# A change to a kernel

A Trainium2 kernel in raw Bass. Each change is traced through the code before it is run; then its result is given, and at the end why.

## The inputs

From the reference program:

~~~python
kernel_name = 'mk_adaln_ffn_d1_seqx_r8_534d3f'
~~~

The reference program's inputs, by name, type and shape:

~~~text
x: float32 [128, 32, 512]
cond_512: float32 [128, 64]
L0_cond_weights: float32 [4, 32, 32, 3]
L0_cond_biases: float32 [4, 32]
L0_cond_mod_w: float32 [4, 32, 64]
L0_cond_mod_b: float32 [4, 32]
L0_ffn_gate_w: float32 [16, 512]
L0_ffn_bias: float32 [16]
L0_ffn_Wg: float32 [16, 256, 512]
L0_ffn_Wu: float32 [16, 256, 512]
L0_ffn_Wd: float32 [16, 512, 256]
L0_ffn_Sg: float32 [256, 512]
L0_ffn_Su: float32 [256, 512]
L0_ffn_Sd: float32 [512, 256]
~~~

## The kernel

This version passes the check below. Parts that the changes do not touch are left out, as marked.

~~~python
from contextlib import ExitStack
import concourse.bass as bass
from concourse import mybir
P = 128
F32 = mybir.dt.float32
F32R = mybir.dt.float32r
BF16 = mybir.dt.bfloat16
I32 = mybir.dt.int32
U32 = mybir.dt.uint32
# ... lines 10 to 16 stand in the diff
    E, _, HC, I2 = Wup.shape
    I, H = I2 // 2, HC * P
    TOPK = 4
    T = B * C
    G = T // P
    NB = P // C
    IC = I // P
    JOB = 2 * P
    MAXJOBS = T // JOB
    assert 2 * MAXJOBS == T // P
    COLS = T // P
    PAD = 2 * P
# ... lines 29 to 38 stand in the diff
    BK = (1 / 8, 3 / 8, 3 / 8, 1 / 8)
    UPK = tuple(2 * b for b in BK)
    R = 4
    ROUNDS = G // R - 1
    LAST = R * ROUNDS
    assert G % R == 0 and R % 2 == 0
    x_rows = x.rearrange("b c l -> (b c) l")
    h_rows = nc.dram_tensor("h_rows", [T + PAD, H], F32, kind="Internal").ap()
    lists = nc.dram_tensor("lists", [P * E * COLS, 2], F32, kind="Internal").ap()
    with ExitStack() as ctx:
        def sb(name, shape, dt=F32):
            return ctx.enter_context(nc.sbuf_tensor(name, shape, dt))
        def sem(name):
            return ctx.enter_context(nc.semaphore(name))
        bank = [ctx.enter_context(nc.psum_tensor(f"bank{i}", [P, 512], F32)) for i in range(8)]
# ... lines 54 to 64 left out
        mats = sb("mats", [P, NT + 4, C])
        wsq = sb("wsq", [P, NL, C, K])
        big = sb("big", [P, NM + 4, Q, C])
        cwt = [sb("cwt_hi", [P, NM, P], F32R), sb("cwt_lo", [P, NM, P], F32R)]
        wsqt = sb("wsqt", [P, NL, P])
        modwt = sb("modwt", [SD, NL, NB, C])
        styt = sb("styt", [SD, B])
        modb = sb("modb", [P, NL])
        cbias = sb("cbias", [P, NL])
        s = sb("s", [P, NL, B])
        s2 = sb("s2", [P, NL, B])
        dv = sb("dv", [P, NL, B])
        d = sb("d", [P, NL, B])
# ... lines 78 to 84 stand in the diff
        gwt = sb("gwt", [P, HC, 2, E], F32R)
        all_lists = sb("all_lists", [P, E * COLS, 2])
        zrow = sb("zrow", [P, H])
        wraw = sb("wraw", [P, HC, 2 * I])
# ... lines 89 to 102 stand in the diff
        hrow = sb("hrow", [P, 2, NB, L // Q])
        orow = sb("orow", [P, 2, L])
        xt = [sb("xt_hi", [P, 2, HC, P], F32R), sb("xt_lo", [P, 2, HC, P], F32R)]
        sg = sb("sg", [P, 2, I])
# ... lines 107 to 131 left out
        before = sb("before", [P, E + 1, E])
# ... lines 133 to 139 left out
        first = sb("first", [P, E + 1])
# ... lines 141 to 148 left out
        sid_next = sb("sid_next", [P, 2], I32)
        xg = sb("xg", [P, 2, H])
        yb = sb("yb", [P, 2, H])
# ... lines 152 to 158 stand in the diff
                 "o_ready h_written0 h_written1 o_written0 o_written1 scattered scattered0 scattered1 "
                 "lists_loaded count_done table_ready ids_ready logit_ready "
                 "gather_id b_gathered0 b_gathered1 b_xt_t b_xt_hi b_xt_lo b_gate b_up b_sg b_z b_zt_hi b_zt_lo "
                 "b_down b_y scatter_id b_added0 b_added1 landed_pool landed_act landed_dve landed_pe landed_sp").split()
        S = {n: sem(n) for n in names}
        LANDS = {nc.gpsimd.engine: "pool", nc.scalar.engine: "act", nc.vector.engine: "dve", nc.tensor.engine: "pe"}
        def land(eng):
            eng.sem_inc(S[f"landed_{LANDS[eng.engine]}"], 1)
        def hi_passes(pe, dst, terms):
            for n, (lhs, rhs, data_moves) in enumerate(terms):
                for a in range(2):
                    r = pe.matmul(dst, lhs[a if data_moves else 0], rhs[0 if data_moves else a],
                                  start=n == 0 and a == 0, stop=False)
            return r
        def lo_passes(pe, dst, terms, last=True):
            for n, (lhs, rhs, data_moves) in enumerate(terms):
                r = pe.matmul(dst, lhs[0 if data_moves else 1], rhs[1 if data_moves else 0],
                              start=False, stop=last and n == len(terms) - 1)
            return r
# ... lines 178 to 180 left out
        def routed(eng, first_job, other_jobs):
# ... lines 182 to 184 left out
            with eng.Fori(0, turns) as p:
                first = eng.value_load(table[0:1, bass.ds(p * 2, 1), 2], min_val=0, max_val=JOBS)
                for u in range(2):
                    i = p * 2 + u
                    def one():
                        at = first_job(i, first, 1 - u)
                        end = eng.value_load(table[0:1, bass.ds(i, 1), 3], min_val=1, max_val=JOBS)
                        with eng.If(first + 1 < end):
                            other_jobs(first, end, at, 1 - u)
                        land(eng)
                        return end
                    if u == 0:
                        first = one()
# ... lines 198 to 212 stand in the diff
                            tap = TAP0[l] + Q * m - back
                            r = copy(big[rows, at + m, lo:hi, :], mats[rows, tap + lo:tap + hi])
            return r
        def of_matrices(src, at, m):
            return big[:, at:at + m].rearrange("p t q c -> p (t q c)") if src is None else bank[src][:, 0:m * P]
        def scored(g, u):
            if isinstance(g, int):
                return 1 if g > LAST else R if g >= R and g % R == 0 else 0
# ... lines 221 to 223 left out
        def _(sp):
            sp.dma_start(modwt[:], modT).then_inc(S["style_loaded"], 16)
            sp.dma_start(styt[:], styleT).then_inc(S["style_loaded"], 16)
# ... lines 227 to 237 stand in the diff
            sp.dma_start(h_rows[T:T + P, :], zrow[:]).then_inc(S["fill_written"], 16)
            sp.dma_start(lists.rearrange("(p n) w -> p n w", p=P), all_lists[:]).then_inc(S["fill_written"], 16)
            def stack(g):
# ... lines 241 to 255 stand in the diff
                        stack(g + 1)
# ... lines 257 to 263 stand in the diff
                    if tail < 1:
                        sp.dma_start(xbase[:, 1 - par, :], x_rows[bass.ds(P * (g + 1), P), :]).then_inc(S[f"base_loaded{1 - par}"], 16)
                if tail < 2:
                    sp.wait_ge(S["h_ready"], g + 1)
                    for q in range(Q):
                        sp.dma_start(h_rows[bass.ds(P * g, P), q * (L // Q):(q + 1) * (L // Q)].rearrange("(b c) w -> c b w", b=NB),
                                     hrow[C * q:C * q + C, par]).then_inc(S[f"h_written{par}"], 16)
            def load_expert(number):
                sp.dma_start(wraw[:], Wup[bass.ds(number, 1)].rearrange("a p c i -> p (a c) i")).then_inc(S["raw_loaded"], 16)
                sp.dma_start(wdraw[:], Wdn[bass.ds(number, 1)].rearrange("a p c h -> p (a c) h")).then_inc(S["raw_loaded"], 16)
# ... lines 274 to 283 left out
            sp.dma_start(xbase[:, 1, :], x_rows[P * (G - 1):P * G, :]).then_inc(S["base_loaded1"], 16)
            body(G - 1, 1, None, tail=1)
            body(G, 0, None, tail=2)
            sp.wait_ge(S["scattered"], 16 * TOPK * R * ROUNDS + 16)
            for par in range(2):
                sp.wait_ge(S[f"scattered{par}"], 16 * TOPK * (R // 2))
# ... lines 290 to 298 left out
        def _(pool):
# ... lines 300 to 313 left out
            assert PAD // P == 2
            for n in range(PAD // P):
                pool.dma_start(out[T + P * n:T + P * n + P, :], zrow[:]).then_inc(S[f"b_added{n}"], 16)
            def scatter(home, r, done):
                land(pool)
                for k in range(TOPK):
# ... lines 320 to 331 stand in the diff
                if r:
                    pool.wait_ge(S["x3_ready"], (LAST + r) * 4 + 4)
                    scatter(2, r, "scattered")
                pool.wait_ge(S["place_ready"], ROUNDS + r + 1)
# ... lines 336 to 338 left out
            pool.wait_ge(S["h_written0"], 16 * Q * (G // 2))
            pool.wait_ge(S["h_written1"], 16 * Q * (G // 2))
            def column(i):
                return pool.value_load(table[0:1, bass.ds(i, 1), 1], min_val=0, max_val=(E - 1) * COLS)
            def gather(u):
                pool.indirect_dma_start(out=xg[:, u, :], out_offset=None, in_=h_rows,
                                        in_offset=bass.IndirectOffsetOnAxis(ap=gid[:, u:u + 1], axis=0)).then_inc(S[f"b_gathered{u}"], 16)
# ... lines 346 to 349 left out
            pool.wait_ge(S["o_written0"], 16 * (G // 2))
            pool.wait_ge(S["o_written1"], 16 * (G // 2))
# ... lines 352 to 365 left out
            def job(j, here, ahead):
# ... lines 367 to 369 left out
                pool.tensor_copy(gid[:], all_ids[:, bass.ds(ahead, 2)]).then_inc(S["gather_id"], 1)
# ... lines 371 to 376 left out
                pool.tensor_copy(sid_next[:], all_ids[:, bass.ds(here, 2)]).then_inc(S["scatter_id"], 1)
            pool.tensor_copy(sid_next[:], pad_i[:]).then_inc(S["scatter_id"], 1)
            experts = pool.value_load(meta[0:1, 1:2], min_val=1, max_val=E)
            with pool.Fori(0, experts) as i:
                here, ahead = column(i), column(i + 1)
                first = pool.value_load(table[0:1, bass.ds(i, 1), 2], min_val=0, max_val=JOBS)
                last = pool.value_load(table[0:1, bass.ds(i, 1), 4], min_val=0, max_val=JOBS - 1)
                with pool.If(first < last):
                    with pool.Fori(first, last) as j:
                        at = in_lists((j - first) * 2 + here, 0, E * COLS - 4)
# ... lines 387 to 395 left out
        def _(act):
            def weights_hi(n, b, c):
                dst = wup[b][0][:, c, :] if c < HC else wdn[b][0][:, c - HC, :]
# ... lines 399 to 401 left out
                act.activation(dst, raw, ACT.Copy).then_inc(S["w_hi"], 1)
            for q in range(Q):
                act.dma_start(modb[C * q:C * q + C, :], mod_b.rearrange("l c -> c l"), allow_slow_non_contiguous=True).then_inc(S["bias_loaded"], 16)
                act.dma_start(cbias[C * q:C * q + C, :], cb.rearrange("l c -> c l"), allow_slow_non_contiguous=True).then_inc(S["bias_loaded"], 16)
            act.dma_start(biasrow[:], ebias.rearrange("(a e) -> a e", a=1).broadcast_to([P, E])).then_inc(S["bias_loaded"], 16)
            act.wait_ge(S["taps_ready"], 1)
            matrices(act, range(Q // 2, Q), lambda dst, src: act.activation(dst, src, ACT.Copy)).then_inc(S["mats_ready"], 1)
            for n, (src, at, m) in enumerate(MATRICES):
                act.wait_ge(S["diag_t"], n + 1) if src is not None else act.wait_ge(S["mats_ready"], 2)
# ... lines 411 to 419 stand in the diff
                                       bias=cB[:, l, bass.ds(g * NB + b, 1)])
                r.then_inc(done, 1)
            def layer0(g):
                act.wait_ge(S["l0_done"], g + 1)
# ... lines 424 to 431 stand in the diff
                if stage:
                    act.wait_ge(S["xt_t"], g)
                    act.activation(xt[0][:, 0].rearrange("p q (b c) -> p q b c", b=NB),
                                   bank[5][:].rearrange("p (b q c) -> p q b c", b=NB, q=Q), ACT.Copy).then_inc(S["xt_hi"], 1)
                if tail < 1:
                    layer0(g + 1)
                if tail < 2:
                    for ph in range(2):
                        act.wait_ge(S["l1_done"], g * 2 + (ph + 1))
                        if stage:
                            act.wait_ge(S["x2_ready"], g * 4 - 2 + 2 * ph)
# ... lines 443 to 445 left out
                if tail < 1 and not (early and g == G - 2):
                    act.wait_ge(S["l0_done"], g + 2)
# ... lines 448 to 453 left out
                for ph in range(2):
                    if ph == 1 and stage:
                        act.wait_ge(S["zt_t"], g)
                        act.activation(zt[0][:, 0].rearrange("p c t -> p (c t)"), bank[7][:, 0:I], ACT.Copy).then_inc(S["zt_hi"], 1)
                    if tail < 2:
                        act.wait_ge(S["l2_done"], g * 2 + (ph + 1))
                        if stage:
                            act.wait_ge(S["x3_ready"], g * 4 - 2 + 2 * ph)
# ... lines 462 to 464 left out
                many = scored(g, u)
                if many:
                    act.wait_ge(S["logit_ready"], g)
                    act.activation(sig[:, 0:many], logit[:, 0:many], ACT.Sigmoid).then_inc(S["sig_ready"], 1)
                if tail < 2:
                    act.wait_ge(S["l3_done"], g + 1)
                    if not (early and g < 2):
                        act.wait_ge(S[f"h_written{par}"], k[0] * (16 * Q))
# ... lines 473 to 475 left out
            act.wait_ge(S["s_ready"], 1)
            first_in(0, 0, 0)
            act.wait_ge(S["dem_psum"], 1)
            act.activation(dv[:].rearrange("p l g -> p (l g)"), bank[4][:, 0:NL * B], ACT.Sqrt,
                           scale=SCALE * SCALE, bias=epsb[:]).then_inc(S["sqrt_done"], 1)
            act.wait_ge(S["gate_loaded"], 16)
            act.activation(gwt[:, :, 0, :], gnat[:], ACT.Copy).then_inc(S["wts_hi"], 1)
            act.wait_ge(S["scales_ready"], 1)
# ... lines 484 to 487 left out
            act.wait_ge(S["scales_ready"], 2)
# ... lines 489 to 497 left out
            def turned_in(j, u):
                act.wait_ge(S["b_xt_t"], j * 2 + (u + 1))
                act.activation(xt[0][:, u].rearrange("p c t -> p (c t)"), bank[4 + u][:], ACT.Copy).then_inc(S["b_xt_hi"], 1)
            for u in range(2):
                turned_in(0, u)
            def job(j, ahead, b):
# ... lines 504 to 509 left out
                def z_in(c):
                    act.wait_ge(S["b_z"], j * 2 + (c + 1))
                    act.activation(zt[0][:, :, c, :], z[:, c, :].rearrange("p (u t) -> p u t", u=2), ACT.Copy).then_inc(S["b_zt_hi"], 1)
# ... lines 513 to 529 left out
        def _(dve):
            count = [0]
            def link(ins):
                ins.then_inc(S["dve_step"], 1)
                count[0] += 1
                dve.wait_ge(S["dve_step"], count[0])
            flat = lambda a: a.rearrange("p l i k -> p (l i) k")
            dve.memset(zrow[:], 0.0)
# ... lines 538 to 546 stand in the diff
            dve.wait_ge(S["iota_done"], 9)
            link(dve.memset(all_lists[:].rearrange("p n w -> p (n w)"), 0.0))
            dve.tensor_copy(all_lists[:, :, 0].rearrange("p (n a) -> p n a", a=2),
                            pad_i[:].rearrange("p (n a) -> p n a", n=1).broadcast_to([P, E * COLS // 2, 2]))
            link(dve.tensor_copy(iota_e[:], iota_ei[:]))
            dve.tensor_copy(tok[:], tok_i[:])
            dve.tensor_scalar(region[:], iota_e[:], float(T), None, ALU.mult)
            link(dve.tensor_scalar(thresh[:], iota_e[:], float(JOB), None, ALU.mult))
            link(dve.tensor_copy(iota_bf[:], iota_b[:]))
# ... lines 556 to 566 stand in the diff
            w = lambda l, k: wnat[:, l, :, k]
            plans = []
            for dd in range(-3, 3):
                plans.append((TAP0[1] + dd + 3, 1, [(UPK[q], dd + q) for q in range(4) if 0 <= dd + q < K]))
            for q in range(6):
                plans.append((TAP0[3] + q, 3, [(BK[q - m], m) for m in range(K) if 0 <= q - m < 4]))
            for n in range(K):
                for at, l, terms in plans:
                    if n < len(terms):
                        c, k = terms[n]
                        if n == 0:
                            r = dve.tensor_scalar(mats[:, at, :], w(l, k), c, None, ALU.mult)
                        else:
                            r = dve.scalar_tensor_tensor(out=mats[:, at, :], in0=w(l, k), scalar=c, in1=mats[:, at, :],
                                                         op0=ALU.mult, op1=ALU.add)
                link(r)
            link(dve.tensor_tensor(wsq[:].rearrange("p l i k -> p (l i k)"), wnat[:].rearrange("p l i k -> p (l i k)"),
                                   wnat[:].rearrange("p l i k -> p (l i k)"), ALU.mult))
            ins = dve.reduce_sum(mats[:, NT:NT + 4, :].rearrange("p l i -> p (l i)"), flat(wsq[:]), AX_X)
            link(ins)
            dve.memset(tsum[:], 0.0).then_inc(S["taps_ready"], 1)
            matrices(dve, range(Q // 2), dve.tensor_copy).then_inc(S["mats_ready"], 1)
            dve.wait_ge(S["s_psum"], 1)
# ... lines 590 to 607 stand in the diff
                return dve.reciprocal(d[:, l:l + 2].rearrange("p l g -> p (l g)"), dv[:, l:l + 2].rearrange("p l g -> p (l g)"))
# ... lines 609 to 617 stand in the diff
            dve.tensor_scalar(cA[:, 3, :], d[:, 3, :], SCALE, None, ALU.mult)
            dve.tensor_scalar(cB[:, 1, :], s[:, 2, :], cbias[:, 1:2], sum(UPK), ALU.mult, ALU.mult)
            dve.tensor_scalar(cB[:, 2, :], s[:, 3, :], cbias[:, 2:3], None, ALU.mult)
            dve.tensor_scalar(cB[:, 3, :], ones[:, 0:B], cbias[:, 3:4], None, ALU.mult)
            for q, w in ((0, 0), (Q - 1, 1)):
                rows = slice(C * q, C * q + C)
                r = dve.tensor_scalar(edge[rows, :, w], s[rows, 2, :], cbias[rows, 1:2], -UPK[0], ALU.mult, ALU.mult)
            link(r)
            dve.memset(tsum[:], 0.0).then_inc(S["scales_ready"], 1)
            dve.wait_ge(S["wts_hi"], len(MATRICES) + 1)
            dve.tensor_tensor(gwt[:, :, 1, :], gnat[:], gwt[:, :, 0, :].bitcast(F32), ALU.subtract).then_inc(S["wts_lo"], 1)
            def weights_lo(n, b, c):
                dst = wup[b][1][:, c, :] if c < HC else wdn[b][1][:, c - HC, :]
                hi = wup[b][0][:, c, :] if c < HC else wdn[b][0][:, c - HC, :]
                raw = wraw[:, c, :] if c < HC else wdraw[:, c - HC, :]
                dve.wait_ge(S["w_hi"], n * (HC + IC) + (c + 1))
                dve.tensor_tensor(dst, raw, hi.bitcast(F32), ALU.subtract).then_inc(S["w_lo"], 1)
            base = [count[0], 0, None]
            def step(ins):
# ... lines 637 to 648 stand in the diff
            across = lambda a, n: a.rearrange("p r (a e) -> p r a e", a=1).broadcast_to([P, a.shape[1], n, a.shape[2]])
            every = lambda a, n: a.rearrange("p (a e) -> p a e", a=1).broadcast_to([P, n, a.shape[1]])
            def choose(number, many):
                dve.wait_ge(S["sig_ready"], number)
                step(dve.tensor_tensor(sc[:, 0:many], sig[:, 0:many], every(biasrow[:], many), ALU.add))
                land(dve)
                for r in range(many):
                    ins = dve.max(top[:, r], sc[:, r])
                step(ins)
                dve.reduce_sum(tsum[:, 0:many], top[:, 0:many, 0:TOPK], AX_X)
                for r in range(many):
                    ins = dve.max_index(topi[:, r], top[:, r], sc[:, r])
                step(ins)
            def mark(home, scatters, many):
# ... lines 663 to 667 left out
                with nc.allow_low_precision(reason="zeros and ones"):
                    dve.reduce_sum(mask[:, 0:many], hot[:, 0:many].rearrange("p r k e -> p r e k"), AX_X).then_inc(S["mask_ready"], 1)
# ... lines 670 to 675 left out
            def settle(number, home, many):
# ... lines 677 to 691 left out
                dve.tensor_tensor(place[:, home, 0:many], lane_i[:, 0:many], col_i[:, 0:many], ALU.add).then_inc(S["place_ready"], 1)
            def body(g, it, u, par, k, tail=0):
                early = isinstance(g, int)
                stage = tail < 3 and not (early and g == 0)
                if stage:
                    dve.wait_ge(S["xt_hi"], g)
                    turned = lambda a: a[:, 0].rearrange("p q (b c) -> p q b c", b=NB)
                    dve.tensor_tensor(turned(xt[1]), bank[5][:].rearrange("p (b q c) -> p q b c", b=NB, q=Q),
                                      turned(xt[0]).bitcast(F32), ALU.subtract).then_inc(S["xt_lo"], 1)
                if tail < 1:
                    layer0(g + 1)
                if early and g > LAST:
                    last = g - LAST
                    settle(ROUNDS + last - 1, *((2, R) if last == 1 else (last % 2, 1)))
                elif not early and u == 2:
                    settle(it + 1, 2, R)
                if tail < 2:
                    for ph in range(2):
                        dve.wait_ge(S["t2_ready"], g * 2 + (ph + 1))
# ... lines 711 to 719 stand in the diff
                    dve.tensor_tensor(z[:, 0, :], z[:, 0, :], bank[6][:, I:2 * I], ALU.mult).then_inc(S["z_ready"], 1)
                for ph in range(2):
                    if ph == 1 and stage:
                        dve.wait_ge(S["zt_hi"], g)
                        dve.tensor_tensor(zt[1][:, 0].rearrange("p c t -> p (c t)"), bank[7][:, 0:I],
                                          zt[0][:, 0].rearrange("p c t -> p (c t)").bitcast(F32), ALU.subtract).then_inc(S["zt_lo"], 1)
                    if tail < 2:
                        two = slice(2 * ph, 2 * ph + 2)
                        half = slice(P // 2, P)
                        if ph == 1:
                            samples = bass.ds(g * NB, NB)
                            dve.wait_ge(S["l2_done"], g * 2 + 2)
                            step(dve.tensor_tensor(t3f[half], bank[1][half, 0:NB], cA[half, 2, samples], ALU.mult))
                            step(dve.tensor_tensor(t3f[half], t3f[half], cB[half, 2, samples], ALU.add))
# ... lines 734 to 740 stand in the diff
                        dve.wait_ge(S["x3_ready"], g * 4 + (2 * ph + 1))
                        if ph == 1:
                            minus(x3[1][half, 1, :, 0], t3f[half], x3[0][half, 1, :, 0])
                        minus(planes[1], turned, planes[0]).then_inc(S["x3_ready"], 1)
                if stage:
                    dve.wait_ge(S["logits_done"], g)
                    seat = (g - 1) % R if early else (u - 1) % R
                    dve.reduce_sum(logit[:, 0 if early and g > LAST else seat], bank[0][:, 0:2 * E].rearrange("p (a e) -> p e a", a=2),
                                   AX_X).then_inc(S["logit_ready"], 1)
                if stage and early and g >= LAST:
                    last = g - LAST
# ... lines 752 to 762 left out
                if stage:
                    dve.wait_ge(S["down_done"], g)
                    dve.wait_ge(S[f"base_loaded{1 - par}"], (k + 1) * 16)
                    if not (early and g < 3):
                        dve.wait_ge(S[f"o_written{1 - par}"], k * 16)
                    dve.tensor_tensor(orow[:, 1 - par, :], xbase[:, 1 - par, :], bank[5][:], ALU.add).then_inc(S["o_ready"], 1)
# ... lines 769 to 788 left out
            rows = lambda a: a.rearrange("p (a e) -> p a e", a=1).broadcast_to([P, E + 1, E])
# ... lines 790 to 815 left out
            dve.tensor_copy(table[:, 0:E, 3], first[:, 1:E + 1]).then_inc(S["table_ready"], 1)
# ... lines 817 to 822 left out
            def turned_in(j, u):
                dve.wait_ge(S["b_xt_hi"], j * 2 + (u + 1))
                dve.tensor_tensor(xt[1][:, u].rearrange("p c t -> p (c t)"), bank[4 + u][:],
                                  xt[0][:, u].rearrange("p c t -> p (c t)").bitcast(F32), ALU.subtract).then_inc(S["b_xt_lo"], 1)
# ... lines 827 to 829 left out
            def job(j, ahead, b, at):
# ... lines 831 to 833 left out
                def glu(c):
                    dve.wait_ge(S["b_sg"], j * 2 + (c + 1))
                    dve.tensor_tensor(z[:, c, :], sg[:, c, :], bank[2 * c][:, 0:JOB], ALU.mult).then_inc(S["dve_step"], 1)
                    dve.wait_ge(S["b_up"], j * 2 + (c + 1))
                    dve.wait_ge(S["dve_step"], j * 2 + (count[0] + c + 1))
                    dve.tensor_tensor(z[:, c, :], z[:, c, :], bank[2 * c + 1][:, 0:JOB], ALU.mult).then_inc(S["b_z"], 1)
                def z_in(c):
                    dve.wait_ge(S["b_zt_hi"], j * 2 + (c + 1))
                    minus(zt[1][:, :, c, :], z[:, c, :].rearrange("p (u t) -> p u t", u=2), zt[0][:, :, c, :]).then_inc(S["b_zt_lo"], 1)
                def weighted(u):
                    dve.wait_ge(S["b_down"], j * 2 + (u + 1))
                    dve.wait_ge(S[f"b_added{u}"], 16 * (j + 2))
                    dve.tensor_scalar(yb[:, u, :], bank[6 + u][:], all_lists[:, bass.ds(at + u, 1), 1], None,
                                      ALU.mult).then_inc(S["b_y"], 1)
# ... lines 848 to 858 left out
            def first_job(i, first, b):
                at = dve.value_load(table[0:1, bass.ds(i, 1), 1], min_val=0, max_val=(E - 1) * COLS)
# ... lines 861 to 867 left out
        def _(pe):
# ... lines 869 to 879 left out
            for l in range(NL):
                r = pe.matmul(bank[4][:, l * B:(l + 1) * B], wsqt[:, l, :], s2[:, l, :], start=True, stop=True)
# ... lines 882 to 884 left out
            def down(u, b):
                return [([x[:, u, c, :] for x in zt], [w[:, c, :] for w in wdn[b]], False) for c in range(IC)]
            def turn_z(u, dst):
# ... lines 888 to 905 stand in the diff
                par = u % 2
                many, number = 0, None
                if early and g > LAST:
                    many, number = R if g == LAST + 1 else 1, ROUNDS + g - LAST - 1
                elif not early and u == 2:
                    many, number = R, it + 1
# ... lines 912 to 915 left out
                if many:
# ... lines 917 to 919 left out
                    for r in range(many):
                        if r:
                            pe.matmul(bank[7][:, r * E:many * E], ones[:], mask[:, 0:many - r], start=False, stop=False)
                        ins = pe.matmul(bank[7][:, r * E:r * E + E], ones[:], mask[:, R], start=False, stop=r == many - 1)
                    ins.then_inc(S["prefix_done"], 1)
                if stage:
# ... lines 926 to 928 left out
                    for c in range(HC):
                        r = pe.transpose(bank[5][:, P * c:P * c + P], hrow[:, 1 - par, c, :], ident[:])
                    r.then_inc(S["xt_t"], 1)
                if tail < 2:
                    if early and g == 0:
                        pe.wait_ge(S["wts_lo"], len(MATRICES) + 1)
                        pe.wait_ge(S["sqrt_done"], 1)
                    if stage:
                        pe.wait_ge(S["h_ready"], g)
# ... lines 938 to 946 stand in the diff
                    if early and g == 1:
                        pe.wait_ge(S["w_lo"], HC + IC)
                    else:
                        pe.wait_ge(S["z_ready"], g - 1)
                    pe.wait_ge(S["xt_hi"], g)
                    hi_passes(pe, bank[6][:], up(0, 0))
                    pe.wait_ge(S["xt_lo"], g)
                    lo_passes(pe, bank[6][:], up(0, 0)).then_inc(S["up_done"], 1)
                if tail < 2:
                    if stage:
# ... lines 957 to 974 stand in the diff
                        pe.wait_ge(S["place_ready"], number)
                    turn_z(0, bank[7]).then_inc(S["zt_t"], 1)
                if stage:
                    if tail < 1:
                        pe.wait_ge(S["t1_ready"], g + 2)
# ... lines 980 to 991 left out
                    lo_passes(pe, bank[5][:], down(0, 0)).then_inc(S["down_done"], 1)
                if tail < 2:
                    pe.wait_ge(S["t2_ready"], g * 2 + 1)
                    dst = bank[1][:].rearrange("p (b w) -> p b w", b=NB)
                    terms = [columns(DOWN, P, lambda a: x3[a][:, 1, :, 0:W // 2]),
# ... lines 997 to 1001 left out
                    lo_passes(pe, dst, terms).then_inc(S["l3_done"], 1)
# ... lines 1003 to 1010 left out
            pe.wait_ge(S["place_ready"], ROUNDS + R)
            pe.matmul(bank[7][:, 0:E], ones[:], mask[:, R], start=True, stop=True).then_inc(S["count_done"], 1)
            def turn_in(j, u):
                pe.wait_ge(S[f"b_gathered{u}"], 16 * (j + 1))
                if isinstance(j, int):
                    pe.wait_ge(S["o_ready"], G)
# ... lines 1017 to 1024 left out
            def job(j, ahead, b):
# ... lines 1026 to 1031 left out
                for c in range(IC):
                    for n, done in enumerate(("b_gate", "b_up")):
                        dst = bank[2 * c + n][:, 0:JOB].rearrange("p (u t) -> p u t", u=2)
                        terms = up_turned(I * n + P * c)
# ... lines 1036 to 1058 left out
            def other_jobs(first, end, at, b):
                with pe.Fori(first + 1, end) as j:
                    job(j, None, b)
            routed(pe, first_job, other_jobs)
def _laid_out(inputs):
    import numpy as np
    x, style, mod_w, gate = (inputs[n] for n in ("x", "cond_512", "L0_cond_mod_w", "L0_ffn_gate_w"))
    Wg, Wu, Wd, Sg, Su, Sd = (inputs[f"L0_ffn_{n}"] for n in ("Wg", "Wu", "Wd", "Sg", "Su", "Sd"))
    NB = P // x.shape[1]
    E, I, H = Wg.shape
# ... lines 1069 to 1076 stand in the diff
        "modT": np.broadcast_to(modT, (*modT.shape[:2], NB, modT.shape[3])),
        "mod_b": inputs["L0_cond_mod_b"],
        "gateT": gate.T.reshape(P, H // P, E),
        "ebias": inputs["L0_ffn_bias"],
        "Wup": up(Wg, Wu),
        "Wdn": down(Wd),
        "Sup": up(Sg, Su),
        "Sdn": down(Sd),
    }
def kernel(**inputs):
# ... lines 1087 to 1096 left out
    B, C, L = inputs["x"].shape
# ... lines 1098 to 1101 left out
~~~

## The check

Each version is built for the chip and then run in the instruction-level simulator with its race detector on. The run must end, and the outputs must be finite and agree with the reference within bounds. A version can fail by a data race, a semaphore race, a deadlock, NaN or inf, wrong values, a read of memory that it has not written, or a refusal by the build. The simulator fills memory that was never written with NaN and refuses most reads of bytes that still belong to an earlier tile.

## Change 1, to the kernel above

~~~diff
--- before.py
+++ after.py
@@ -10,7 +10,7 @@
 ALU = mybir.AluOpType
 ACT = mybir.ActivationFunctionType
 AX_X = mybir.AxisListType.X
-def mk_adaln_ffn(nc, x, styleT, cw, cb, modT, mod_b, gateT, ebias, Wup, Wdn, Sup, Sdn, out):
+def mk_adaln_ffn(nc, x, xq, styleT, cw, cb, modT, mod_b, gateT, ebias, Wup, Wdn, Sup, Sdn, out):
     B, C, L = x.shape
     NL, _, _, K = cw.shape
     SD = styleT.shape[0]
@@ -29,10 +29,13 @@
     TAPS = (3, 6, 3, 6)
     TAP0 = (0, 3, 9, 12)
     NT = sum(TAPS)
-    UP, SAME, DOWN, SQ = K, K + 1, K + 3, K + 6
-    NM = K + 6
+    FIRST, UP, SAME, DOWN, SQ = 0, 2, 3, 5, 8
+    NM = 8
     Q = P // C
     W = 2 * L // Q
+    V = L // Q
+    VP = xq.shape[3]
+    STACKS = 4
     SCALE = 1.0 / float(C * K * K) ** 0.5
     assert L == 512 and H == L and C * NB == P and 2 * I == 512 and NL == 4 and K == 3
     JOBS = TOPK * T // JOB + E
@@ -78,7 +81,6 @@
         cA = sb("cA", [P, NL, B])
         cB = sb("cB", [P, NL, B])
         edge = sb("edge", [P, B, 2])
-        own = sb("own", [P, 3, G])
         epsb = sb("epsb", [P, 1])
         biasrow = sb("biasrow", [P, E])
         gnat = sb("gnat", [P, HC, E])
@@ -89,14 +91,14 @@
         wdraw = sb("wdraw", [P, IC, H])
         wup = [[sb(f"wup{b}_{x}", [P, HC, 2 * I], F32R) for x in ("hi", "lo")] for b in range(2)]
         wdn = [[sb(f"wdn{b}_{x}", [P, IC, H], F32R) for x in ("hi", "lo")] for b in range(2)]
-        xraw = sb("xraw", [P, 2, L])
+        xraw = sb("xraw", [P, 2, NB, VP])
         xbase = sb("xbase", [P, 2, L])
-        x0 = [sb("x0_hi", [P, L + 2], F32R), sb("x0_lo", [P, L + 2], F32R)]
-        x1p = sb("x1p", [P, 2, 2, L // 2], F32R)
-        x1 = sb("x1", [P, 2, NB, W], F32R)
-        x2 = [sb("x2_hi", [P, NB, W + 2], F32R), sb("x2_lo", [P, NB, W + 2], F32R)]
+        x0 = [sb("x0_hi", [P, NB, VP], F32R), sb("x0_lo", [P, NB, VP], F32R)]
+        x1p = sb("x1p", [P, 2, NB, V], F32R)
+        x1 = sb("x1", [P, 2, NB, 2, V], F32R)
+        x2 = [sb("x2_hi", [P, NB, 2, V + 2], F32R), sb("x2_lo", [P, NB, 2, V + 2], F32R)]
         x3 = [sb("x3_hi", [P, 2, NB, W // 2 + 2], F32R), sb("x3_lo", [P, 2, NB, W // 2 + 2], F32R)]
-        t1 = sb("t1", [P, 2, L // 2])
+        t1 = sb("t1", [P, NB, V])
         t2 = sb("t2", [P, NB, W])
         t3 = sb("t3", [P, NB, W])
         t3f = sb("t3f", [P, NB])
@@ -152,7 +154,7 @@
         names = ("style_loaded taps_loaded bias_loaded gate_loaded iota_done consts_done dve_step taps_ready mats_ready wsqt_ready "
                  "s_psum diag_t wts_hi wts_lo dem_psum sqrt_done s_ready scales_ready "
                  "raw_loaded w_hi w_lo fill_written "
-                 "x_loaded0 x_loaded1 base_loaded0 base_loaded1 x0_hi x0_lo "
+                 "x_loaded0 x_loaded1 xs_ready base_loaded0 base_loaded1 x0_hi x0_lo "
                  "l0_done l1_done l2_done l3_done t1_ready t2_ready t3_ready h_ready "
                  "x1_ready x1_stacked x2_ready x3_ready xt_t xt_hi xt_lo up_done sg_ready z_ready "
                  "logits_done sig_ready mask_ready prefix_done place_ready zt_t zt_hi zt_lo down_done "
@@ -198,15 +200,14 @@
                     else:
                         with eng.If(i < experts):
                             one()
-        MATRICES = ((0, 0, K), (1, SAME, 2), (2, DOWN, 3), (None, UP, 1))
+        MATRICES = ((0, FIRST, 2), (1, SAME, 2), (2, DOWN, 3), (None, UP, 1))
         def matrices(eng, blocks, copy):
             for q in blocks:
                 rows = slice(C * q, C * q + C)
-                copy(big[rows, 0:K, q, :], mats[rows, 0:K])
                 copy(big[rows, SQ:SQ + 4, q, :], mats[rows, NT:NT + 4])
                 lo, hi = max(0, 2 * q - 4), min(Q, 2 * q + 2)
                 copy(big[rows, UP, lo:hi, :], mats[rows, TAP0[1] + 4 - 2 * q + lo:TAP0[1] + 4 - 2 * q + hi])
-                for at, many, l, back in ((SAME, 2, 2, q + 1), (DOWN, 3, 3, 2 * q)):
+                for at, many, l, back in ((FIRST, 2, 0, q), (SAME, 2, 2, q + 1), (DOWN, 3, 3, 2 * q)):
                     for m in range(many):
                         lo, hi = max(0, back - Q * m), min(Q, back - Q * m + TAPS[l])
                         if lo < hi:
@@ -227,11 +228,11 @@
             for q in range(Q):
                 sp.dma_start(wnat[C * q:C * q + C].rearrange("o l i k -> o l (i k)"),
                              cw.rearrange("l o i k -> o l (i k)")).then_inc(S["taps_loaded"], 16)
-            sp.dma_start(xraw[:, 0, :], x_rows[0:P, :]).then_inc(S["x_loaded0"], 16)
+            sp.dma_start(xraw[:, 0], xq[0]).then_inc(S["x_loaded0"], 16)
             sp.dma_start(gnat[:], gateT).then_inc(S["gate_loaded"], 16)
             sp.dma_start(wraw[:], Sup).then_inc(S["raw_loaded"], 16)
             sp.dma_start(wdraw[:], Sdn).then_inc(S["raw_loaded"], 16)
-            sp.dma_start(xraw[:, 1, :], x_rows[P:2 * P, :]).then_inc(S["x_loaded1"], 16)
+            sp.dma_start(xraw[:, 1], xq[1]).then_inc(S["x_loaded1"], 16)
             for g in range(2):
                 sp.dma_start(xbase[:, g, :], x_rows[P * g:P * g + P, :]).then_inc(S[f"base_loaded{g}"], 16)
             sp.wait_ge(S["consts_done"], 1)
@@ -241,15 +242,15 @@
                 sp.wait_ge(S["x1_ready"], g * 2 + 2)
                 if not (isinstance(g, int) and g == 0):
                     sp.wait_ge(S["l1_done"], g * 2)
-                for q, (plane, src, dst) in enumerate(((1, 0, 1), (0, 0, 0), (1, 0, 0), (0, 1, 0))):
-                    n = W - src - dst
-                    for b in range(NB):
-                        sp.dma_start(x1[C * q:C * q + C, :, b, dst:dst + n].bitcast(F32),
-                                     x1p[C * b:C * b + C, :, plane, src:src + n].bitcast(F32)).then_inc(S["x1_stacked"], 16)
+                for plane, to, part, rows, back in ((0, 1, 0, 3, 0), (0, 0, 3, 1, 1), (1, 0, 1, 3, 0), (1, 3, 0, 1, -1)):
+                    dst = slice(max(back, 0), V + min(back, 0))
+                    src = slice(max(-back, 0), V + min(-back, 0))
+                    sp.dma_start(x1[C * to:C * (to + rows), :, :, plane, dst].rearrange("p a b u -> p (a b) u").bitcast(F32),
+                                 x1p[C * part:C * (part + rows), :, :, src].rearrange("p a b u -> p (a b) u").bitcast(F32)).then_inc(S["x1_stacked"], 16)
             stack(0)
             sp.wait_ge(S["x0_hi"], 1)
             sp.wait_ge(S["x0_lo"], 1)
-            sp.dma_start(xraw[:, 0, :], x_rows[P * 2:P * 3, :]).then_inc(S["x_loaded0"], 16)
+            sp.dma_start(xraw[:, 0], xq[2]).then_inc(S["x_loaded0"], 16)
             def body(g, par, k, head=False, tail=0):
                 if tail < 2:
                     if tail < 1 or g < G - 1:
@@ -257,7 +258,7 @@
                     if tail < 1 and not (isinstance(g, int) and g == G - 3):
                         sp.wait_ge(S["x0_hi"], g + 2)
                         sp.wait_ge(S["x0_lo"], g + 2)
-                        sp.dma_start(xraw[:, 1 - par, :], x_rows[bass.ds(P * (g + 3), P), :]).then_inc(S[f"x_loaded{1 - par}"], 16)
+                        sp.dma_start(xraw[:, 1 - par], xq[bass.ds(g + 3, 1)].rearrange("a p b v -> p (a b) v")).then_inc(S[f"x_loaded{1 - par}"], 16)
                 if not head:
                     sp.wait_ge(S["o_ready"], g)
                     sp.dma_start(out[bass.ds(P * (g - 1), P), :], orow[:, 1 - par, :]).then_inc(S[f"o_written{1 - par}"], 16)
@@ -320,12 +321,24 @@
                     pool.indirect_dma_start(
                         out=lists, out_offset=bass.IndirectOffsetOnAxis(ap=place[:, home, r, k:k + 1], axis=0),
                         in_=entry[:, home, r, k, :], in_offset=None).then_inc(S[done], 16)
+            def scaled(g, par, k):
+                pool.wait_ge(S[f"x_loaded{par}"], 16 * (k + 1))
+                land(pool)
+                pool.tensor_tensor(xraw[:, par], xraw[:, par], s[:, 0, bass.ds(g * NB, NB)].rearrange("p (b a) -> p b a", a=1).broadcast_to([P, NB, VP]),
+                                   ALU.mult).then_inc(S["xs_ready"], 1)
+            pool.wait_ge(S["s_ready"], 1)
+            for g in range(R + 2):
+                scaled(g, g % 2, g // 2)
             with pool.Fori(0, ROUNDS - 1) as it:
-                pool.wait_ge(S["place_ready"], it + 1)
                 for r in range(R):
-                    if r:
+                    scaled(it * R + (R + 2 + r), r % 2, it * (R // 2) + (R + 2 + r) // 2)
+                    if r == 0:
+                        pool.wait_ge(S["place_ready"], it + 1)
+                    else:
                         pool.wait_ge(S["x2_ready" if r == 2 else "x3_ready"], it * (4 * R) + 4 * (R + 2 + r // 2) + 4)
                     scatter(2, r, "scattered")
+            for g in range(LAST + 2, G):
+                scaled(g, g % 2, g // 2)
             pool.wait_ge(S["place_ready"], ROUNDS)
             scatter(2, 0, "scattered")
             for r in range(R):
@@ -411,9 +424,9 @@
                 act.activation(cwt[0][:, at:at + m, :].rearrange("p t m -> p (t m)"), of_matrices(src, at, m),
                                ACT.Copy).then_inc(S["wts_hi"], 1)
             def first_in(g, par, k):
-                act.wait_ge(S[f"x_loaded{par}"], 16 * (k + 1))
+                act.wait_ge(S["xs_ready"], g + 1)
                 land(act)
-                act.activation(x0[0][:, 1:L + 1], xraw[:, par, :], ACT.Copy, scale=own[:, 0, bass.ds(g, 1)]).then_inc(S["x0_hi"], 1)
+                act.activation(x0[0][:], xraw[:, par], ACT.Copy).then_inc(S["x0_hi"], 1)
             def evac(g, samples, src, dst, l, done):
                 for n, b in enumerate(samples):
                     r = act.activation(dst[:, n], src[:, n], ACT.Identity, scale=cA[:, l, bass.ds(g * NB + b, 1)],
@@ -424,8 +437,7 @@
                 if not (isinstance(g, int) and g == 0):
                     act.wait_ge(S["x1_ready"], g * 2)
                 land(act)
-                act.activation(t1[:], bank[0][:].rearrange("p (w two) -> p two w", two=2), ACT.Identity,
-                               scale=own[:, 1, bass.ds(g, 1)], bias=own[:, 2, bass.ds(g, 1)]).then_inc(S["t1_ready"], 1)
+                evac(g, range(NB), bank[0][:].rearrange("p (b v) -> p b v", b=NB), t1, 0, S["t1_ready"])
             def body(g, u, par, k, tail=0):
                 early = isinstance(g, int)
                 stage = not (early and g == 0)
@@ -538,9 +550,9 @@
             dve.memset(epsb[:], 1e-8)
             dve.memset(big[:].rearrange("p t b c -> p (t b c)"), 0.0)
             for a in range(2):
-                dve.memset(x0[a][:, 0:L + 2:L + 1].bitcast(F32), 0.0)
-                dve.memset(x1[:, a, :, 0:W:W - 1].bitcast(F32), 0.0)
-                dve.memset(x2[a][:, :, W:W + 2].bitcast(F32), 0.0)
+                dve.memset(x1[:, a, :, 0, 0].bitcast(F32), 0.0)
+                dve.memset(x1[:, a, :, 1, V - 1].bitcast(F32), 0.0)
+                dve.memset(x2[a][:, :, :, V:V + 2].bitcast(F32), 0.0)
                 dve.memset(x3[a][:, 1, :, 0:1].bitcast(F32), 0.0)
             dve.memset(edge[:].rearrange("p b w -> p (b w)"), 0.0)
             link(dve.memset(mask[:, R, :], 0.0))
@@ -556,11 +568,6 @@
             dve.tensor_tensor(before[:], iota_bf[:].rearrange("p (i a) -> p i a", a=1).broadcast_to([P, E + 1, E]),
                               iota_e[:].rearrange("p (a e) -> p a e", a=1).broadcast_to([P, E + 1, E]), ALU.is_gt)
             dve.memset(tsum[:], 0.0).then_inc(S["consts_done"], 1)
-            def owns(n, a):
-                for b in range(NB):
-                    rows = slice(C * b, C * b + C)
-                    r = dve.tensor_copy(own[rows, n, :], a[rows, 0, :].rearrange("p (g b) -> p g b", b=NB)[:, :, b])
-                return r
             dve.wait_ge(S["taps_loaded"], 16 * Q)
             for l in (0, 2):
                 dve.tensor_copy(mats[:, TAP0[l]:TAP0[l] + 3, :], wnat[:, l].rearrange("p i k -> p k i"))
@@ -590,18 +597,18 @@
             dve.wait_ge(S["bias_loaded"], 16 * (2 * Q + 1))
             link(dve.tensor_tensor(s[:], bank[4][:].rearrange("p (l b) -> p l b", l=NL),
                                    modb[:].rearrange("p (l a) -> p l a", a=1).broadcast_to([P, NL, B]), ALU.add))
-            link(dve.tensor_tensor(s2[:], s[:], s[:], ALU.mult))
-            owns(0, s).then_inc(S["s_ready"], 1)
+            dve.tensor_tensor(s2[:], s[:], s[:], ALU.mult).then_inc(S["s_ready"], 1)
             dve.wait_ge(S["diag_t"], 4)
             dve.tensor_copy(wsqt[:].rearrange("p l m -> p (l m)"), bank[5][:]).then_inc(S["wsqt_ready"], 1)
             for n, (src, at, m) in enumerate(MATRICES):
                 dve.wait_ge(S["wts_hi"], n + 1)
                 dve.tensor_tensor(cwt[1][:, at:at + m, :].rearrange("p t m -> p (t m)"), of_matrices(src, at, m),
                                   cwt[0][:, at:at + m, :].rearrange("p t m -> p (t m)").bitcast(F32), ALU.subtract).then_inc(S["wts_lo"], 1)
+            def minus(lo, src, hi):
+                return dve.tensor_tensor(lo, src, hi.bitcast(F32), ALU.subtract)
             def first_in(g, par, k):
                 dve.wait_ge(S["x0_hi"], g + 1)
-                dve.scalar_tensor_tensor(out=x0[1][:, 1:L + 1], in0=xraw[:, par, :], scalar=own[:, 0, bass.ds(g, 1)],
-                                         in1=x0[0][:, 1:L + 1].bitcast(F32), op0=ALU.mult, op1=ALU.subtract).then_inc(S["x0_lo"], 1)
+                minus(x0[1][:], xraw[:, par], x0[0][:]).then_inc(S["x0_lo"], 1)
             first_in(0, 0, None)
             dve.wait_ge(S["sqrt_done"], 1)
             def inverse(l):
@@ -609,9 +616,7 @@
             link(inverse(0))
             stt = dve.scalar_tensor_tensor
             stt(out=cA[:, 0, :], in0=d[:, 0, :], scalar=SCALE, in1=d[:, 1, :], op0=ALU.mult, op1=ALU.mult)
-            link(dve.tensor_scalar(cB[:, 0, :], d[:, 1, :], cbias[:, 0:1], None, ALU.mult))
-            owns(1, cA)
-            owns(2, cB).then_inc(S["scales_ready"], 1)
+            dve.tensor_scalar(cB[:, 0, :], d[:, 1, :], cbias[:, 0:1], None, ALU.mult).then_inc(S["scales_ready"], 1)
             link(inverse(2))
             stt(out=cA[:, 1, :], in0=s[:, 1, :], scalar=SCALE, in1=s[:, 2, :], op0=ALU.mult, op1=ALU.mult)
             stt(out=cA[:, 2, :], in0=d[:, 2, :], scalar=SCALE, in1=s[:, 3, :], op0=ALU.mult, op1=ALU.mult)
@@ -637,12 +642,10 @@
                 base[1] += 1
                 ins.then_inc(S["dve_step"], 1)
                 dve.wait_ge(S["dve_step"], base[0] + base[1] if base[2] is None else base[2] + base[1])
-            def minus(lo, src, hi):
-                return dve.tensor_tensor(lo, src, hi.bitcast(F32), ALU.subtract)
             def layer0(g):
                 dve.wait_ge(S["t1_ready"], g + 1)
                 if not (isinstance(g, int) and g == 0):
-                    dve.wait_ge(S["x1_stacked"], g * (16 * Q * NB))
+                    dve.wait_ge(S["x1_stacked"], g * (16 * STACKS))
                 dve.tensor_copy(x1p[:, 0], t1[:]).then_inc(S["x1_ready"], 1)
                 dve.wait_ge(S["x1_ready"], g * 2 + 1)
                 minus(x1p[:, 1], t1[:], x1p[:, 0]).then_inc(S["x1_ready"], 1)
@@ -711,9 +714,10 @@
                         two = slice(2 * ph, 2 * ph + 2)
                         ends = t2[:, two, 0:W:W - 1]
                         step(dve.tensor_tensor(ends, ends, edge[:, bass.ds(g * NB + 2 * ph, 2), :], ALU.add))
-                        dve.tensor_copy(x2[0][:, two, 0:W], t2[:, two, :]).then_inc(S["x2_ready"], 1)
+                        blocks = t2[:, two, :].rearrange("p b (r v) -> p b r v", r=2)
+                        dve.tensor_copy(x2[0][:, two, :, 0:V], blocks).then_inc(S["x2_ready"], 1)
                         dve.wait_ge(S["x2_ready"], g * 4 + (2 * ph + 1))
-                        minus(x2[1][:, two, 0:W], t2[:, two, :], x2[0][:, two, 0:W]).then_inc(S["x2_ready"], 1)
+                        minus(x2[1][:, two, :, 0:V], blocks, x2[0][:, two, :, 0:V]).then_inc(S["x2_ready"], 1)
                 if stage:
                     dve.wait_ge(S["sg_ready"], g)
                     step(dve.tensor_tensor(z[:, 0, :], sg[:, 0, :], bank[6][:, 0:I], ALU.mult))
@@ -734,7 +738,7 @@
                         dve.wait_ge(S["t3_ready"], g * 2 + (ph + 1))
                         step(dve.memset(t3[half, two, W - 1], 0.0))
                         planes = [x[:, :, two, 1:W // 2 + 1] for x in x3]
-                        turned = t3[:, two, :].rearrange("p b (i r) -> p r b i", r=2)
+                        turned = t3[:, two, :].rearrange("p b (r i) -> p r b i", r=2)
                         if ph == 1:
                             dve.tensor_copy(x3[0][half, 1, :, 0], t3f[half])
                         dve.tensor_copy(planes[0], turned).then_inc(S["x3_ready"], 1)
@@ -888,18 +892,19 @@
                 for c in range(IC):
                     r = pe.transpose(dst[:, P * c:P * c + P], z[:, u, P * c:P * c + P], ident[:])
                 return r
+            def columns(m, rows, data):
+                return [w[0:rows, m, :] for w in cwt], [data(a) for a in range(2)], True
             def layer0(g):
                 if isinstance(g, int) and g == 0:
                     pe.wait_ge(S["wts_lo"], len(MATRICES))
                 else:
                     pe.wait_ge(S["t1_ready"], g)
-                same = [([w[:, k, :] for w in cwt], [x[:, k:k + L] for x in x0], True) for k in range(K)]
+                dst = bank[0][:].rearrange("p (b v) -> p b v", b=NB)
+                same = [columns(FIRST + m, P, lambda a: x0[a][:, :, m:m + V]) for m in range(2)]
                 pe.wait_ge(S["x0_hi"], g + 1)
-                hi_passes(pe, bank[0][:], same)
+                hi_passes(pe, dst, same)
                 pe.wait_ge(S["x0_lo"], g + 1)
-                lo_passes(pe, bank[0][:], same).then_inc(S["l0_done"], 1)
-            def columns(m, rows, data):
-                return [w[0:rows, m, :] for w in cwt], [data(a) for a in range(2)], True
+                lo_passes(pe, dst, same).then_inc(S["l0_done"], 1)
             def body(g, it, u, tail=0):
                 early = isinstance(g, int)
                 stage = tail < 3 and not (early and g == 0)
@@ -938,9 +943,9 @@
                         pe.wait_ge(S["t2_ready"], g * 2)
                     for ph in range(2):
                         both = slice(2 * ph, 2 * ph + 2)
-                        dst = bank[1 + ph][:].rearrange("p (b w) -> p b w", b=2)
-                        terms = [columns(UP, P, lambda a: x1[:, a, both, :])]
-                        pe.wait_ge(S["x1_stacked"], (g + 1) * (16 * Q * NB))
+                        dst = bank[1 + ph][:]
+                        terms = [columns(UP, P, lambda a: x1[:, a, both].rearrange("p b r v -> p (b r v)"))]
+                        pe.wait_ge(S["x1_stacked"], (g + 1) * (16 * STACKS))
                         hi_passes(pe, dst, terms)
                         lo_passes(pe, dst, terms).then_inc(S["l1_done"], 1)
                 if stage:
@@ -957,18 +962,24 @@
                         pe.wait_ge(S["t3_ready"], g * 2)
                     for ph in range(2):
                         both = slice(2 * ph, 2 * ph + 2)
-                        dst = bank[3 + ph][:].rearrange("p (b w) -> p b w", b=2)
-                        terms = [columns(SAME, P, lambda a: x2[a][:, both, 0:W]),
-                                 columns(SAME + 1, P, lambda a: x2[a][:, both, 1:W + 1])]
-                        first = [columns(SAME + 1, P, lambda a: x2[a][:, :, 0])]
+                        dst = bank[3 + ph][:].rearrange("p (b r v) -> p b r v", b=2, r=2)
+                        here = [columns(SAME, P, lambda a: x2[a][:, both, :, 0:V])]
+                        following = [[columns(SAME + 1, P, lambda a: x2[a][:, both, 1 - r, r:r + V])] for r in range(2)]
+                        first = [columns(SAME + 1, P, lambda a: x2[a][:, :, 0, 0])]
                         pe.wait_ge(S["x2_ready"], g * 4 + (2 * ph + 1))
                         if ph == 1:
                             hi_passes(pe, bank[1][:, 0:NB], first)
-                        hi_passes(pe, dst, terms)
+                        hi_passes(pe, dst, here)
+                        for r in range(2):
+                            for a in range(2):
+                                pe.matmul(dst[:, :, r], cwt[a][:, SAME + 1, :], following[r][0][1][0], start=False, stop=False)
                         pe.wait_ge(S["x2_ready"], g * 4 + (2 * ph + 2))
                         if ph == 1:
                             lo_passes(pe, bank[1][:, 0:NB], first)
-                        lo_passes(pe, dst, terms).then_inc(S["l2_done"], 1)
+                        lo_passes(pe, dst, here, last=False)
+                        for r in range(2):
+                            ins = lo_passes(pe, dst[:, :, r], following[r], last=r == 1)
+                        ins.then_inc(S["l2_done"], 1)
                 if stage:
                     pe.wait_ge(S["z_ready"], g)
                     if many:
@@ -1069,8 +1080,14 @@
     up = lambda g, u: np.concatenate([g, u], -2).swapaxes(-1, -2).reshape(*g.shape[:-2], P, H // P, 2 * I)
     down = lambda d: d.swapaxes(-1, -2).reshape(*d.shape[:-2], I // P, P, H).swapaxes(-2, -3)
     modT = mod_w.transpose(2, 0, 1)[:, :, None, :]
+    B, C, L = x.shape
+    Q, V = P // C, C * x.shape[2] // P
+    padded = np.zeros((B, C, 1 + Q * (V + 2)), x.dtype)
+    padded[:, :, 1:L + 1] = x
+    xq = padded[:, :, :Q * (V + 2)].reshape(B // NB, NB, C, V + 2, Q).transpose(0, 4, 2, 1, 3).reshape(B // NB, P, NB, V + 2)
     return {
         "x": x,
+        "xq": xq,
         "styleT": style.T,
         "cw": inputs["L0_cond_weights"],
         "cb": inputs["L0_cond_biases"],
~~~

### Trace

1. Hunks in order.
- The signature gains `xq`. FIRST/UP/SAME/DOWN/SQ become 0, 2, 3, 5, 8, NM becomes 8, and V, VP and STACKS appear.
- `own` goes. xraw, x0, x1p, x1, x2 and t1 change shape.
- Semaphore `xs_ready` is added.
- MATRICES and `matrices` build layer 0 as two blocks.
- SP loads `xq` into xraw and stacks x1 with four DMAs.
- Pool gains `scaled`, in a prologue, in the Fori and in a tail.
- ACT `first_in` waits on `xs_ready`, and `layer0` uses `evac`.
- DVE memsets, `first_in`, `s_ready`, `scales_ready`, layer0's stacked count, and the x2 and x3 views change.
- PE layer 0, 1 and 2 operands change.
- The host builds xq.

2. Sizes. NB*C = P with NB = 4 (`two`, `both` cover four samples), so C = 32, Q = 4, W = 256, V = 128. The padded row has 1+4*130 = 521 columns; xq uses 520, and `reshape(..., V + 2, Q)` gives element (v,q) = x[4v+q-1]. So VP = 130. In `matrices`, FIRST has back = q: m=0 fills blocks q..3 and m=1 fills 0..q-2, from three taps. Output block q at v reads x[4v+q-1 .. 4v+q+1], which is right. The reads x0[m:m+128] end at 129, inside 130.

3. Is `big` long enough? SQ:SQ+4 is 8..11 in NM+4 = 12 rows. FIRST takes 0-1, UP 2, SAME 3-4, DOWN 5-7, with no overlap. `of_matrices` for m=2 gives 256 columns on both sides.

4. Stacking. Four DMAs per tile, each +16, make 64 = 16*STACKS, matching the DVE wait `g * (16 * STACKS)` and the PE wait with g+1. For plane 0, parts 0-2 go to rows 1-3 unshifted, and part 3 goes to row 0 shifted by one with column 0 zero from `x1[:, a, :, 0, 0]`. For plane 1, parts 1-3 go to rows 0-2, and part 0 goes to row 3 with the last column zero. Every byte has a writer.

5. x2 in layer 2. `here` covers the bank with start on its first pass. `following` for r=0 reads block 1 from 0 and for r=1 reads block 0 from 1 up to column 128, which the V:V+2 memset zeroes. Positions alternate as the two parities, and three hi/lo products are made for each term. The `turned` view of t3 follows the same split: plane r is block r.

6. The moved `s_ready`. It now rides on the s2 multiply, issued after `link` has waited for s. Pool reads s after `pool.wait_ge(S["s_ready"], 1)`, so s is complete. `cA` was linked with `inverse(0)` before; stt and the cB op follow one another, and only the second increments `scales_ready`. The printed ACT consumer waits for it. DVE's queue is strict FIFO by the Trainium skill, though its DRAIN is described as no data-visibility fence; the signal is thus for cB with cA issued earlier on that in-order engine. The first reader also sits behind omitted lines, so this stays minor.

7. The in-place xraw multiply. Pool waits `x_loaded{par}` 16*(k+1), ACT waits `xs_ready` g+1, and DVE waits `x0_hi` g+1. SP reloads the buffer after x0_hi and x0_lo reach g+2 for the tile in it. The readers are closed off. Both operands are in SBUF, legal for Pool.

8. Now the Pool order. The prologue runs scaled(0..5), giving xs_ready = 6. In the Fori, it=0, r=0: `scaled(it * R + (R + 2 + r), ...)` is scaled(6), giving xs_ready = 7; then `pool.wait_ge(S["place_ready"], it + 1)`, i.e. 1, then a scatter. Only at r=1 does scaled(7) raise xs_ready to 8. Can place_ready reach 1 with xs_ready at 7?

9. Who raises place_ready first? `settle(it + 1, 2, R)` in DVE body `not early and u == 2`; the early calls need g > LAST and are for round ROUNDS and later. Which g is u == 2 at it=0? Seats are `(g - 1) % R if early else (u - 1) % R`, so g and u agree modulo 4 if seats do not collide: g = 2, 6, 10... Round 1 needs the logits of tiles 0..3, and tile 3's are summed in body 4, so g=2 is impossible. It is g = 6. The removed-and-kept Pool waits agree: after the first scatter, r=1 waits x3_ready 4*6+4 = 28, the end of tile 6.

10. What precedes settle in DVE body 6? `if tail < 1: layer0(g + 1)` stands before it, so layer0(7): `dve.wait_ge(S["t1_ready"], g + 1)` with 8. t1_ready 8 comes from ACT layer0(7), which waits l0_done 8; that comes from PE layer0(7), which waits `x0_hi` 8; that comes from ACT first_in(7), which waits `S["xs_ready"], g + 1` = 8.

11. Close the loop. xs_ready 8 needs scaled(7) on Pool, behind the place_ready 1 wait. place_ready 1 needs DVE past layer0(7). layer0(7) needs xs_ready 8. Is there another source of xs_ready? Only `scaled` increments it. Is there another way for x0_hi to reach 8? `first_in` alone does so, once per tile. Could Pool's queue run scaled(7) earlier? Its waits stand in program order on one sequencer.

12. Did the passing version have this cycle? There ACT waited for `x_loaded`, fed by SP with, for tile 7, no dependence on Pool's place_ready wait, so Pool could sit at place_ready 1 freely. The dependence is new. A prologue one tile longer would change the arithmetic, but `range(R + 2)` stops at tile 5. Does the trip exist? The Fori runs ROUNDS - 1 trips; with at least one trip the wait is met. The code's sliced rounds and LAST handling presume that loop.

13. Ranking. Data layout, counts and buffer reuse hold in the printed lines. The Pool–DVE–ACT–PE cycle at tile 7 is certain on every schedule, before any output is complete. The forecast is a hang: Pool at place_ready 1, ACT at xs_ready 8, DVE at t1_ready 8.

Verdict before the run: it deadlocks (chance of passing: 7 in 100).

### Result

The version deadlocked.

~~~text
DeadlockException: Deadlock detected!
simulate(): machine quiescent with 38 timeline(s) still parked — deadlock:
  core 0 I-1431: parked on SemWait { wait: SyncWait { sync_type: semaphore, id: 124, ant_name: Some("xs_ready"), wait_mode: sem_ge_reg, wait_value: None, wait_reg: Some("Activation_tmp_1428") }, receive_overhead_ns: 4 }
  core 0 I-2860: parked on SemWait { wait: SyncWait { sync_type: semaphore, id: 145, ant_name: Some("sg_ready"), wait_mode: sem_ge_reg, wait_value: None, wait_reg: Some("DVE_tmp_2666") }, receive_overhead_ns: 7 }
  core 0 I-404: parked on SemWait { wait: SyncWait { sync_type: semaphore, id: 151, ant_name: Some("place_ready"), wait_mode: sem_ge_reg, wait_value: None, wait_reg: Some("Pool_tmp_401") }, receive_overhead_ns: 8 }
  core 0 I-4695: parked on SemWait { wait: SyncWait { sync_type: semaphore, id: 146, ant_name: Some("z_ready"), wait_mode: sem_ge_reg, wait_value: None, wait_reg: Some("PE_tmp_4491") }, receive_overhead_ns: 29 }
[cut]
~~~

## Trying a fix

Step 11 holds: Pool is parked on `place_ready`, ACT on `xs_ready`. Values sit in registers; DVE at `sg_ready` and PE at `z_ready` suggest body 5, likely one before step 10's `layer0(7)`. `scaled` must run one tile further ahead, before each `place_ready` wait.

~~~diff
--- before.py
+++ after.py
@@ -328,9 +328,9 @@
                                    ALU.mult).then_inc(S["xs_ready"], 1)
             pool.wait_ge(S["s_ready"], 1)
-            for g in range(R + 2):
+            for g in range(R + 3):
                 scaled(g, g % 2, g // 2)
             with pool.Fori(0, ROUNDS - 1) as it:
                 for r in range(R):
-                    scaled(it * R + (R + 2 + r), r % 2, it * (R // 2) + (R + 2 + r) // 2)
+                    scaled(it * R + (R + 3 + r), (r + 1) % 2, it * (R // 2) + (R + 3 + r) // 2)
                     if r == 0:
                         pool.wait_ge(S["place_ready"], it + 1)
@@ -338,5 +338,5 @@
                         pool.wait_ge(S["x2_ready" if r == 2 else "x3_ready"], it * (4 * R) + 4 * (R + 2 + r // 2) + 4)
                     scatter(2, r, "scattered")
-            for g in range(LAST + 2, G):
+            for g in range(LAST + 3, G):
                 scaled(g, g % 2, g // 2)
             pool.wait_ge(S["place_ready"], ROUNDS)
~~~

The first trip now raises `xs_ready` to 8 before `place_ready` 1, and to 9 before `x3_ready` 28. SP loads tile 7 once `x0_hi` and `x0_lo` reach 6, so no new cycle appears. Prologue, trips and tail still cover each tile once, with parity following the shift. Wrong values or a race in the new layouts, hidden by the hang, remain the main risk. Chance of passing: 82 in 100.

The patched version passed the check.

The run confirms that scaling one tile further ahead ends the hang, and that the changed layouts agree with the reference; the patched version was not run on a chip. The patch cures the fault and keeps the in-place scaling on Pool. It adds no wait: Pool only scales tiles 6 to `LAST + 2` one turn earlier. The three changed lines were run together, so none is proven alone. Placing body 5 rests on left-out call sites, as the try's "suggest" and "likely" admit.

## Why change 1 failed

The rule comes from the code: waits on one engine stand in program order, so Pool can feed a tile only after every wait in front of it. A wait on a later result of the pipeline therefore needs the feed to be far enough ahead already.

The earlier kernel was safe here because ACT waited for `x_loaded`, which for tile 7 did not depend on Pool's `place_ready` wait.

A chip would hang too (not run); the Trainium skill's page on debugging hangs lists unsatisfiable semaphore waits as a cause.

The trace in hindsight. The trace's forecast of a deadlock was right. Steps 8 and 9 decided it: `xs_ready` 7 against `place_ready` 1 due in body 6.

- Step 13, "DVE at t1_ready 8", is false: the message has DVE on `sg_ready`. Step 10's chain through body 6 is a true dependence, but DVE stopped earlier, likely in body 5. PE's `z_ready` wait was missed.
- Step 2, "m=0 fills blocks q..3", is false for q = 0: `min(Q, back - Q * m + TAPS[l])` is 3, so blocks 0..2.
- Step 6, "`cA` was linked with `inverse(0)`", is false: that link covers `d` only, and `cA` follows it.

The patched version settles the layout and stacking steps, and step 6's doubt, for the simulator only.

To carry over. When work that feeds the main pipeline moves onto an engine that also waits for that pipeline's later results, count how many tiles ahead the feed must be before each such wait, following each consumer's own queue order.
